# A change to a kernel

A Trainium2 kernel in raw Bass. Each change is traced through the code before it is run; then its result is given, and at the end why.

## The inputs

From the reference program:

~~~python
kernel_name = 'mk_gnn_resnorm_d4_gnn_r8_8fa63c'
~~~

The reference program's inputs, by name, type and shape:

~~~text
x: float32 [6250, 128]
src: int32 [106250]
dst: int32 [106250]
edge_attr_128: float32 [106250, 128]
edge_attr_16: float32 [106250, 16]
edge_attr_64: float32 [106250, 64]
L0_gnn_eps: float32 [4]
L0_gnn_W1: float32 [4, 128, 128]
L0_gnn_b1: float32 [4, 128]
L0_gnn_bn1_g: float32 [4, 128]
L0_gnn_bn1_b: float32 [4, 128]
L0_gnn_W2: float32 [4, 128, 128]
L0_gnn_b2: float32 [4, 128]
L0_gnn_bn2_g: float32 [4, 128]
L0_gnn_bn2_b: float32 [4, 128]
L0_gnn_obn_g: float32 [4, 128]
L0_gnn_obn_b: float32 [4, 128]
L0_gnn_ln_g: float32 [128]
L0_gnn_ln_b: float32 [128]
L0_gnn_fp_W1: float32 [128, 256]
L0_gnn_fp_b1: float32 [256]
L0_gnn_fp_ln1_g: float32 [256]
L0_gnn_fp_ln1_b: float32 [256]
L0_gnn_fp_W2: float32 [256, 128]
L0_gnn_fp_b2: float32 [128]
L0_gnn_fp_ln2_g: float32 [128]
L0_gnn_fp_ln2_b: float32 [128]
L1_gnn_W_S_w: float32 [128, 128]
L1_gnn_W_S_b: float32 [128]
L1_gnn_W_T_w: float32 [128, 128]
L1_gnn_W_T_b: float32 [128]
L1_gnn_T_w: float32 [128, 64]
L1_gnn_T_b: float32 [128]
L2_gnn_We: float32 [16, 128]
L2_gnn_be: float32 [128]
L2_gnn_W1: float32 [4, 128, 128]
L2_gnn_b1: float32 [4, 128]
L2_gnn_W2: float32 [4, 128, 128]
L2_gnn_b2: float32 [4, 128]
L2_gnn_gamma: float32 [4, 128]
L2_gnn_beta: float32 [4, 128]
L3_gnn_WQ: float32 [128, 128]
L3_gnn_WK: float32 [128, 128]
L3_gnn_WV: float32 [128, 128]
L3_gnn_WE: float32 [128, 128]
L3_gnn_bn_gamma: float32 [128]
L3_gnn_bn_beta: float32 [128]
~~~

## The kernel

This version passes the check below. Parts that the changes do not touch are left out, as marked.

~~~python
from contextlib import ExitStack
import numpy as np
import concourse.bass as bass
from concourse import mybir
F32, I32, U8, U16 = mybir.dt.float32, mybir.dt.int32, mybir.dt.uint8, mybir.dt.uint16
BF16 = mybir.dt.bfloat16
ALU, ACT = mybir.AluOpType, mybir.ActivationFunctionType
PE_E, DVE_E, SP_E = mybir.EngineType.PE, mybir.EngineType.DVE, mybir.EngineType.SP
ds = bass.ds
N, E, D = 6250, 106250, 128
P = 128
LAYERS = 4
# ... lines 13 to 19 left out
PER = 4
RING = 4
COLS = -(-E // (P * PER * RING)) * PER * RING
E_PAD = COLS * P
# ... lines 24 to 26 left out
BKT = NTILES + 1
# ... lines 28 to 30 left out
GROUPS = ((E + (UNIT - 1) * NTILES * NTILES) // UNIT + NTILES * (P - 1)) // P + 1
Q = 8
COPIES = 16
TRIPS = -(-GROUPS // (2 * Q)) * 2
GROUPS = TRIPS * Q
UNITS = GROUPS * P
SLOTS = UNITS * UNIT
SURE = E // GSLOTS
GCOLS = -(-GROUPS // P)
HB = 8
PIECES = 8
PGROUPS = GROUPS // PIECES
# ... lines 43 to 48 stand in the diff
SWEEPS = NBLK // SLOTS_PS
AX = A64 + 2
REC = 328
AT_EH, AT_EA, AT_A64, AT_META = 0, D, 2 * D, 2 * D + AX
MSG_W = UNIT * D
XT, HT, AC, NA, RE = range(5)
def weight_columns():
    at, where = 0, {}
    for name, width in (("w1", LAYERS * D), ("w2", LAYERS * D), ("v1", LAYERS * D), ("v2", LAYERS * D),
                        ("f1", 2 * D), ("f2", 2 * D), ("ws", D), ("wt", D), ("we", D), ("kv", 2 * D), ("q", D)):
        where[name] = at
        at += width
# ... lines 61 to 127 left out
class Chain:
    def __init__(self, eng, sem):
        self.eng, self.sem, self.n, self.base, self.k = eng, sem, 0, None, 0
    def mark(self, ins):
        ins.then_inc(self.sem, 1)
# ... lines 133 to 136 left out
    def wait(self):
        self.eng.wait_ge(self.sem, self.n if self.base is None else self.base + self.k)
    def link(self, ins):
        self.mark(ins)
        self.wait()
    def trip(self, i, per):
# ... lines 143 to 146 left out
def program(nc, A):
    ctx = ExitStack()
    with ctx:
        def sb(name, shape, dt=F32):
            return ctx.enter_context(nc.sbuf_tensor(name, shape, dt))
        def sem(name):
            return ctx.enter_context(nc.semaphore(name))
        def sems(name, n=RING):
            return [sem(f"{name}{k}") for k in range(n)]
        rec = nc.dram_tensor("rec", [SLOTS + GSLOTS, REC], F32).ap()
        pair_s = nc.dram_tensor("pair_s", [2 * UNITS, 2], I32).ap()
# ... lines 158 to 164 stand in the diff
        rec_units = rec.rearrange("(u j) w -> u (j w)", j=UNIT)
        rec_gpj = rec[0:SLOTS, :].rearrange("(g p j) w -> p g j w", p=P, j=UNIT)
        node_bytes = {w: node_row[w].bitcast(U8).ap() for w in "ds"}
        big = sb("big", [P, 5 * NODES_PAD])
        weights = sb("weights", [P, W_N])
        rows = sb("rows", [P, R_N])
        feats = sb("feats", [P, C_N])
        attr_w = sb("attr_w", [AX, D])
        node = {w: sb(f"node_{w}", [P, GROUPS * UNIT], U8) for w in "ds"}
        unit_at = {w: sb(f"unit_at_{w}", [P, GROUPS], I32) for w in "ds"}
        src_at = sb("src_at", [P, GROUPS * UNIT], I32)
        tile_at = sb("tile_at", [1, 4, GROUPS], I32)
        last_at = sb("last_at", [1, BKT], I32)
        gath = sb("gath", [P, Q, MSG_W])
# ... lines 179 to 182 left out
        iota = sb("iota", [P, P])
        part = sb("part", [P, 1])
        one = sb("one", [P, 1])
        ident = sb("ident", [P, P])
# ... lines 187 to 193 left out
        ps = ctx.enter_context(nc.psum_tensor("ps", [P, 8, 512], F32))
# ... lines 195 to 207 left out
        def part_of_big(shape, start=None):
            if start is not None:
                at[0] = start
            n = int(np.prod(shape[1:]))
            v = big[0:shape[0], at[0]:at[0] + n]
            at[0] += n
            assert at[0] <= 5 * NODES_PAD
            if len(shape) == 5:
                v = v.rearrange("p (a b c d) -> p a b c d", a=shape[1], b=shape[2], c=shape[3])
            elif len(shape) == 4:
                v = v.rearrange("p (a b c) -> p a b c", a=shape[1], b=shape[2])
            elif len(shape) == 3:
                v = v.rearrange("p (a b) -> p a b", a=shape[1])
            return v
        meta_e = part_of_big([P, COLS, 3], HT * NODES_PAD).bitcast(I32)
        tiles_of_e = part_of_big([P, 2, COLS])
        tile_f = {w: tiles_of_e[:, k, :] for k, w in enumerate("ds")}
        oh_e = part_of_big([P, RING * PER * BKT]).bitcast(BF16)\
            .rearrange("p (r t k b) -> p r t k b", r=RING, t=2, k=PER)
        prod = part_of_big([P, PER, 2, BKT])
        look = part_of_big([P, PER, 2])
        rank_e = part_of_big([P, PER])
        unit_i = part_of_big([P, PER]).bitcast(I32)
        same = part_of_big([P, PER, PER * P])
        earlier = part_of_big([P, PER * P])
        lower = earlier[:, (PER - 1) * P:]
        before = part_of_big([P, P])
        ones = part_of_big([P, P])
# ... lines 236 to 242 stand in the diff
        attr_t = part_of_big([P, RING, PER * P])
        a16_t = gath[0:A16_4, 0:RING, 0:P]
        key_i = {w: part_of_big([P, COLS]).bitcast(I32) for w in "ds"}
        key_f = part_of_big([P, COLS])
        assert at[0] <= 5 * NODES_PAD
        rec_r = part_of_big([P, RING, PER, REC], XT * NODES_PAD)
        bucket = part_of_big([P, COLS])
        assert at[0] <= HT * NODES_PAD
        small = gath[:, 4:8, :].rearrange("p a b -> p (a b)")
        sm_at = [0]
        def of_small(shape):
# ... lines 254 to 259 left out
        base_u = of_small([BKT, 2, BKT])
        quad, some, blank_f = (of_small([BKT, BKT]) for _ in range(3))
        groups_of = of_small([BKT, 2])
        start_of = of_small([BKT, 2])
        groups_b = of_small([BKT, 2, P])
        starts_row = of_small([P, 2, BKT])
        le = of_small([P, BKT])
        col_part = of_small([P, GCOLS])
        tiles_f = of_small([P, 2, GCOLS])
        last_f = of_small([1, BKT])
        trash_at = of_small([P, 1])
        blank_at = sb("blank_at", [BKT, BKT], I32)
# ... lines 272 to 278 stand in the diff
        pair = part_of_big([P, GROUPS, 2], AC * NODES_PAD).bitcast(I32)
        group_at = part_of_big([P, GROUPS]).bitcast(I32)
        pair_to = part_of_big([P, GROUPS]).bitcast(I32)
        pair_blank = row_b[:, 0:2, :].rearrange("p a b -> p (a b)")[:, 0:GROUPS * 8].bitcast(I32)\
            .rearrange("p (g w) -> p g w", w=2)
        att_re = part_of_big([P, Q // 2, UNIT * REC], RE * NODES_PAD)
        att_gath = gath[:, :, :].rearrange("p r f -> p (r f)")[:, 0:(Q // 2 - 1) * UNIT * REC]\
            .rearrange("p (r w) -> p r w", w=UNIT * REC)
        assert UNIT * REC <= R_AT["v_b2"]
        def att_slot(q):
            if q < Q // 2:
                return att_re[:, q, :]
            return att_gath[:, q - Q // 2, :] if q < Q - 1 else rows[:, 0:UNIT * REC]
        ea_r = part_of_big([P, Q, MSG_W], HT * NODES_PAD)
        kv_r = part_of_big([P, RING, PER, 2 * D], NA * NODES_PAD)
        eh_r = part_of_big([P, RING, PER, D])
# ... lines 295 to 297 left out
        sc_r = gath[:, 4:8, :].rearrange("p r (h d) -> p r h d", d=DH)
        hots = onehot[:, :, 0:UNIT * NT].rearrange("p r (k e) -> p r k e", e=NT)
        ea_kept = sem("ea_kept")
        stage_done = sem("stage_done")
        keys_in, vals_in, loaded = sem("keys_in"), sem("vals_in"), sem("loaded")
        consts, pool_step = sem("consts"), sem("pool_step")
        dve_chain, score_chain = sem("dve_chain"), sem("score_chain")
        blank_made, zeroed, tail_blank = sem("blank_made"), sem("zeroed"), sem("tail_blank")
        keys_made, keys_turned, keys_kept, keys_out = sem("keys_made"), sem("keys_turned"), sem("keys_kept"), sems("keys_out", 2)
        hist_hot, hist_read = sem("hist_hot"), sem("hist_read")
        table_step, table_sums = sem("table_step"), sem("table_sums")
        rows_made, rows_moved = sem("rows_made"), sem("rows_moved")
        last_blank, unit_blank = sem("last_blank"), sem("unit_blank")
# ... lines 311 to 316 stand in the diff
        pair_made, pair_out, rows_out, src_in = sem("pair_made"), sem("pair_out"), sem("rows_out"), sem("src_in")
        pair_in, words_made = sem("pair_in"), sem("words_made")
        stored, gathered, ea_in = (sems(k, Q) for k in ("stored", "gathered", "ea_in"))
        row_in = sems("row_in", 2 * Q // RING)
        row_hot, rows_mm, evicted = sem("row_hot"), sem("rows_mm"), sem("evicted")
        onehot_ready, seg_done, seg_added = sem("onehot_ready"), sem("seg_done"), sem("seg_added")
        msg_sum, msg_ready = sem("msg_sum"), sem("msg_ready")
        distances = sem("distances")
        attn_ready, score_ready, exp_done = sem("attn_ready"), sem("score_ready"), sem("exp_done")
        q_hot, q_rows = sem("q_hot"), sem("q_rows")
        kv_in, eh_in = sems("kv_in"), sems("eh_in")
        attn_hot, attn_sums = sem("attn_hot"), sem("attn_sums")
        q_row_in = sems("q_row_in", Q)
        hidden_full, hidden_free = sem("hidden_full"), sem("hidden_free")
        added = sem("added")
        ln_fifth = sem("ln_fifth")
        mm_full, mm_free = sem("mm_full"), sem("mm_free")
        act_blk = sem("act_blk")
        var_ready, std_ready = sem("var_ready"), sem("std_ready")
        stat_ready = sem("stat_ready")
        ln_part = sem("ln_part")
        io_done = sem("io_done")
        fifth_stored = sem("fifth_stored")
# ... lines 340 to 372 left out
        def tiles_of(engine, which, g, count_):
            return nc.values_load_multi_w_load_instructions(
                tile_at[0:1, which, ds(g, count_)], engines=[engine], min_val=0, max_val=NODES_PAD - P,
                skip_runtime_bounds_check_because="they are tile numbers times a width")[1]
# ... lines 377 to 379 left out
        unit_ring = gath[:, :, :].rearrange("p r (k f) -> p r k f", f=D)
# ... lines 381 to 385 left out
        def _(sp):
            def setup(n):
# ... lines 388 to 390 left out
                for dst, src in ((weights[:, :], A["weights"]), (feats[:, :], A["feats"]),
                                 (rows[:, :], A["rows"].partition_broadcast(P)),
# ... lines 393 to 396 left out
                sp.dma_start(rec_units[SURE * P:UNITS + P, :].rearrange("(g p) w -> p g w", p=P),
                             blank.rearrange("p j w -> p (j w)").unsqueeze(1)
                             .to_broadcast([P, GROUPS + 1 - SURE, UNIT * REC])).then_inc(tail_blank, 16)
# ... lines 400 to 403 left out
            def prepare():
                sp.wait_ge(rows_made, 1)
                with nc.allow_non_contiguous_dma(reason="a few hundred values"):
                    sp.dma_start(tile_row.rearrange("a k p -> p a k"), tiles_i[:, :, :]).then_inc(rows_moved, 16)
                sp.wait_ge(tail_blank, 16)
                with sp.Fori(0, BKT) as i:
                    c = sp.value_load(last_at[0:1, ds(i, 1)], min_val=0, max_val=UNITS - P)
                    sp.dma_start(rec_units[ds(c, P), :], blank.rearrange("p j w -> p (j w)")).then_inc(last_blank, 16)
                sp.wait_ge(rows_moved, 16)
                sp.dma_start(tile_at[:, :, :], tile_row.rearrange("a k p -> a (k p)")[:, 0:GROUPS].unsqueeze(0))\
                  .then_inc(rows_moved, 16)
            def scatter(n):
# ... lines 416 to 423 stand in the diff
                            sp.wait_ge(ranked, RING * i + q - RING + 1)
                            sp.wait_ge(turned, RING * i + q - RING + 1)
# ... lines 426 to 432 stand in the diff
                                         A["attr16_t"][:, ds(((i * RING + q) * PER + k) * P, P)]).then_inc(att_in[q], 16)
                rolled(sp, LOADS, trip)
                sp.wait_ge(rows_moved, 32)
                sp.wait_ge(zeroed, 16 * 2)
                sp.wait_ge(loaded, 16 * (5 + PER))
                for q in range(RING):
                    sp.wait_ge(rec_out[q], 16 * PER * LOADS)
                sp.nop(nofuse=True).then_inc(stage_done, 1)
            def metadata(n):
                for k in range(PIECES):
                    g = slice(k * PGROUPS, (k + 1) * PGROUPS)
# ... lines 444 to 489 left out
            def attn(n):
                def load_row(i, q):
                    sp.dma_start(row_b[:, q // RING, q % RING * GSLOTS:(q % RING + 1) * GSLOTS],
                                 node_bytes["d"][ds((i * Q + q) * GSLOTS, GSLOTS)].partition_broadcast(P))\
# ... lines 494 to 511 left out
        def _(pool):
            def setup(n):
                pool.iota(iota[:, :], [[1, P]], base=0, channel_multiplier=0,
                          allow_small_or_imprecise_dtypes=True).then_inc(consts, 1)
                pool.iota(part[:, :], [[0, 1]], base=0, channel_multiplier=1,
                          allow_small_or_imprecise_dtypes=True).then_inc(consts, 1)
                pool.memset(ident[:, :], 0.0).then_inc(pool_step, 1)
# ... lines 519 to 522 left out
                pool.affine_select(out=ident[:, :], in_=ident[:, :], compare_op=ALU.not_equal, fill=1.0, base=0,
# ... lines 524 to 528 left out
            def scatter(n):
# ... lines 530 to 536 left out
                def trip(i, first):
# ... lines 538 to 547 left out
                rolled(pool, LOADS, trip)
            def metadata(n):
                pool.iota(pair[:, :, 1], [[P, GROUPS]], base=0, channel_multiplier=1).then_inc(pool_step, 1)
                pool.iota(group_at, [[P, GROUPS]], base=0, channel_multiplier=0).then_inc(pool_step, 1)
# ... lines 552 to 558 left out
            def edges(n, way, l):
# ... lines 560 to 566 left out
                for g in range(GROUPS):
# ... lines 568 to 570 left out
                    pool.indirect_dma_start(
                        att_slot(q) if way == "attr" else gath[:, q, :], None, units,
                        bass.IndirectOffsetOnAxis(ap=unit_at[w][:, g:g + 1], axis=0)).then_inc(gathered[q], 16)
            def attn(n):
                for g in range(GROUPS):
                    q = g % RING
                    if g >= RING:
                        pool.wait_ge(attn_ready, g - RING + 1)
                    for k in range(PER):
                        pool.indirect_dma_start(
                            kv_r[:, q, k, :], None, table["kv"],
                            bass.IndirectOffsetOnAxis(ap=src_at[:, g * PER + k:g * PER + k + 1], axis=0))\
                            .then_inc(kv_in[q], 16)
            walk(pool, setup=setup, scatter=scatter, metadata=metadata, edges=edges, attn=attn)
        @block.tensor
# ... lines 586 to 597 stand in the diff
                    for r in range(2):
                        pe.wait_ge(hist_hot, 2 * i + r + 1)
                        for k in range(HB):
                            last = pe.matmul(ps[0:BKT, 0, 0:BKT], oh_h[:, r, 0, k, :], oh_h[:, r, 1, k, :],
                                             start=first and r == 0 and k == 0, stop=True, skip_group_check=True)
                        last.then_inc(hist_read, 1)
                rolled(pe, COLS // HB // 2, trip)
                pe.wait_ge(table_step, 1)
                pe.transpose(ps[0:BKT, 3, 0:BKT], hist_u[:, 0, :], ident[0:BKT, 0:BKT]).then_inc(table_sums, 1)
                pe.wait_ge(table_step, 2)
                for w in range(2):
                    pe.matmul(ps[:, 4, w * 64:w * 64 + BKT], groups_b[:, w, :], before[0:BKT, 0:BKT], start=True, stop=True)
                pe.matmul(ps[:, 4, 128:128 + BKT], groups_b[:, 0, :], ident[0:BKT, 0:BKT], start=True, stop=True)
                pe.matmul(ps[0:BKT, 5, 0:2], before[0:BKT, 0:BKT], groups_of[:, :], start=True, stop=True)\
                  .then_inc(table_sums, 1)
                pe.wait_ge(table_step, 3)
                pe.transpose(ps[0:BKT, 6, 0:BKT], base_u[:, 1, :], ident[0:BKT, 0:BKT]).then_inc(table_sums, 1)
# ... lines 615 to 620 stand in the diff
                        pe.wait_ge(pair_hot, g + 1)
                        pe.wait_ge(tab_kept, g + 1)
                        for k in range(PER):
                            last = pe.matmul(run, oh_e[:, q, 0, k, :], oh_e[:, q, 1, k, :], start=False, stop=True,
                                             skip_group_check=True)
                        last.then_inc(run_ready, 1)
                        pe.wait_ge(turned, g + 1)
                        if not (first and q < 2):
                            pe.wait_ge(looked, g - 1)
                        for k in range(PER):
                            last = pe.matmul(ps[:, 3 * r, k * 2 * BKT:(k + 1) * 2 * BKT], turned_e[:, r, k * P:(k + 1) * P],
                                             tab[:, r, :], start=True, stop=True)
                        last.then_inc(look_ready, 1)
                        pe.wait_ge(att_in[q], 16 * (1 + PER) * (i + 1))
                        if not first or q >= 2:
                            pe.wait_ge(rec_ready, g - 1)
                        for k in range(PER):
                            c = slice(k * P, (k + 1) * P)
# ... lines 639 to 645 stand in the diff
                base, laps_before = n["edges"] * GROUPS, n["edges"] * TRIPS
                def rows_of(i, first, last):
                    at_ = tiles_of(PE_E, nat_row, i * Q, Q)
                    for q in range(Q):
                        g, r = i * Q + q, q % RING
                        pe.wait_ge(row_hot, base + g + 1)
                        if not (first and q < RING):
                            pe.wait_ge(evicted, base + g - RING + 1)
                        for j in range(UNIT):
                            c = slice(j * P, (j + 1) * P)
                            ins = pe.matmul(ps[:, r, c], onehot[0:NT, r, c], big[0:NT, ds(at_[q] + NA * NODES_PAD, D)],
# ... lines 657 to 679 left out
            def attn(n):
# ... lines 681 to 686 left out
                def sums(g, q):
# ... lines 688 to 692 left out
                    for k in range(PER):
                        last = pe.matmul(ps[:, q, P:P + NT], gath[:, q, k * D:(k + 1) * D], hots[:, q, k, :],
# ... lines 695 to 730 left out
            def to_nat(n, src, dst):
                def one(j, s):
                    for k in range(2):
                        last = pe.transpose(ps[0:NT, s, k * D:(k + 1) * D], T(src)[:, j * BLK + k * NT:j * BLK + (k + 1) * NT],
                                            ident[:, :])
                    return last
                blocks(n, one, fixed=True)
            def to_t(n, src, w, off, dst):
                def one(j, s):
                    for k in range(2):
                        at_ = src * NODES_PAD + off + (2 * j + k) * w
                        last = pe.transpose(ps[:, s, k * NT:(k + 1) * NT],
                                            big[0:NT, at_:at_ + D],
                                            ident[0:NT, 0:NT])
# ... lines 745 to 759 left out
            def norm_out(n, src, dst, func, tab):
                def one(j, s):
                    for k in range(2):
                        last = pe.transpose(ps[0:NT, s, k * D:(k + 1) * D],
                                            T(XT)[:, j * BLK + k * NT:j * BLK + (k + 1) * NT], ident[:, :])
                    return last
                blocks(n, one, fixed=True, ready=lambda j: pe.wait_ge(added, n["norm_out"] * NBLK + j + 1))
            def layer_norm(n, b, w, g, h, relu, to, tab, have):
# ... lines 768 to 775 left out
                def one(j, s):
                    for k in range(2):
                        at_ = b * NODES_PAD + (2 * j + k) * w
                        last = pe.transpose(ps[:, s, k * NT:(k + 1) * NT], big[0:NT, at_:at_ + D], ident[0:NT, 0:NT])
# ... lines 780 to 792 left out
                        last = pe.matmul(ps[0:NT, s, k * D:(k + 1) * D],
                                         T(HT)[:, j * BLK + k * NT:j * BLK + (k + 1) * NT], weight("v2", l * D),
                                         start=True, stop=True)
                    return last
                hidden(0)
                blocks(n, one, fixed=True)
            walk(pe, buckets=buckets, scatter=scatter, edges=edges, attn=attn, linear=linear, to_nat=to_nat, to_t=to_t,
                 linear_nat=linear_nat, norm_linear=norm_linear, norm_out=norm_out, layer_norm=layer_norm, conv=conv)
        @block.scalar
        def _(act):
            def buckets(n):
                for b in range(-(-COLS // P)):
# ... lines 805 to 817 stand in the diff
                def keep_table(g, q, first):
                    act.wait_ge(run_ready, g + 1)
                    if not first:
                        act.wait_ge(look_ready, g - 1)
                    act.activation(tab[:, q % 2, 0:BKT], ps[0:BKT, 2, 0:BKT], ACT.Copy).then_inc(tab_kept, 1)
                def load_a64(g, q, trip):
                    if trip is not None:
                        act.wait_ge(rec_out[q], 16 * PER * trip)
                    act.dma_start(rec_r[:, q, :, AT_A64:AT_A64 + A64],
                                  A["attr64"].rearrange("(c p) w -> p c w", p=P)[:, ds(g * PER, PER), :])\
                       .then_inc(att2_in[q], 16)
                def evict(g, q):
                    act.wait_ge(rec_mm, g + 1)
                    r = q % 2
                    act.activation(rec_r[:, q, :, AT_EH:AT_EH + D], ps[:, 4 + r, :].rearrange("p (k f) -> p k f", f=D),
                                   ACT.Copy)
# ... lines 834 to 837 left out
                def trip(i, head, last):
# ... lines 839 to 848 left out
                trip(0, 0, False)
                trip(1, 1, False)
                with act.Fori(2, LOADS - 1) as i:
                    trip(i, 2, False)
                trip(LOADS - 1, 2, True)
                evict(RING * LOADS - 1, RING - 1)
            def edges(n, way, l):
                w = own[way][0]
                base, laps_before = n["edges"] * GROUPS, n["edges"] * TRIPS
                def load_rows(i, k, w=w):
                    act.dma_start(row_b[:, k, :],
                                  node_bytes[w][ds(i * (2 * Q * GSLOTS) + k * RING * GSLOTS, RING * GSLOTS)]
                                  .partition_broadcast(P)).then_inc(row_in[k], 16)
                def keep_rows(i, first, last):
                    for h in range(2):
                        for q in range(Q):
# ... lines 865 to 867 left out
                            act.activation(unit_ring[:, q, :, :], ps[:, q % RING, :].rearrange("p (k f) -> p k f", f=D),
                                           ACT.Copy).then_inc(evicted, 1)
# ... lines 870 to 880 left out
                if way == "msg":
                    with act.Fori(0, TRIPS) as i:
                        for q in range(Q):
                            act.wait_ge(msg_sum, n["edges", way] * GROUPS + Q * i + q + 1)
                            act.activation(gath[:, q, :], gath[:, q, :], ACT.Relu).then_inc(msg_ready, 1)
            def attn(n):
                def one_hots(g, q, wait):
                    if wait:
                        act.wait_ge(attn_sums, g - RING + 1)
                    for k in range(PER):
                        last = act.activation(hots[:, q, k, :], iota[:, 0:NT], ACT.Abs, scale=-1.0,
# ... lines 892 to 898 left out
                def lap(i, first, last):
                    for q in range(RING):
# ... lines 901 to 904 left out
                        act.activation(sc_r[:, q, :, :], heads[:, q, :].unsqueeze(2)
                                       .to_broadcast([P, PER * HEADS, DH]), ACT.Exp, scale=1.0 / DH ** 0.5)\
# ... lines 907 to 928 left out
            def to_nat(n, src, dst):
                evacuate(n, lambda j, s: act.activation(
                    big[0:NT, ds(dst * NODES_PAD + j * 2 * D, 2 * D)], ps[0:NT, s, 0:2 * D], ACT.Copy), True)
            def to_t(n, src, w, off, dst):
                evacuate(n, lambda j, s: act.activation(T(dst)[:, ds(j * BLK, BLK)], ps[:, s, 0:BLK], ACT.Copy), True)
# ... lines 934 to 955 left out
            def norm_out(n, src, dst, func, tab):
                base = n["blocks"] * NBLK
                def out(i):
                    for s in range(SLOTS_PS):
                        act.wait_ge(mm_full, base + SLOTS_PS * i + s + 1)
                        act.activation(big[0:NT, ds(NA * NODES_PAD + s * 2 * D + i * (SLOTS_PS * 2 * D), 2 * D)],
                                       ps[0:NT, s, 0:2 * D], ACT.Copy).then_inc(mm_free, 1)
# ... lines 963 to 974 left out
            def layer_norm(n, b, w, g, h, relu, to, tab, have):
# ... lines 976 to 978 left out
                def out(i):
# ... lines 980 to 985 left out
                    if to is not None:
                        for s in range(SLOTS_PS):
                            act.wait_ge(mm_full, base + SLOTS_PS * i + s + 1)
                            act.activation(T(to)[:, ds(s * BLK + i * (SLOTS_PS * BLK), BLK)], ps[:, s, 0:BLK],
                                           ACT.Copy).then_inc(mm_free, 1)
# ... lines 991 to 1029 left out
        def _(dve):
            ch, sch = Chain(dve, dve_chain), Chain(dve, score_chain)
            def setup(n):
# ... lines 1033 to 1040 left out
                dve.memset(pair_blank[:, :, 1], UNITS)
                ch.link(dve.tensor_scalar(trash_at, part[:, :], float(UNITS), None, ALU.add))
                dve.memset(blank[:, :, AT_META + 1:AT_META + 3].bitcast(I32), 255)
                dve.tensor_copy(blank[:, :, AT_META + 3].bitcast(I32), trash_at.to_broadcast([P, UNIT])).then_inc(blank_made, 1)
                dve.nop(nofuse=True).then_inc(stage_done, 1)
            def buckets(n):
                dve.wait_ge(keys_in, 32)
                for w in "ds":
                    t = tile_f[w]
                    ch.link(dve.tensor_copy(key_f, key_i[w]))
                    ch.link(dve.tensor_scalar(t, key_f, 1.0 / NT, -0.5 * (NT - 1) / NT, ALU.mult, ALU.add))
                    ch.link(dve.tensor_scalar(t, t, MAGIC, None, ALU.add))
# ... lines 1053 to 1059 stand in the diff
                            dve.wait_ge(hist_read, 2 * i + r - 1)
                        for k, w in enumerate("ds"):
                            last = dve.tensor_tensor(
                                oh_h[:, r, k, :, :], iota[:, 0:BKT].unsqueeze(1).to_broadcast([P, HB, BKT]),
                                tile_f[w][:, ds((2 * i + r) * HB, HB)].unsqueeze(2).to_broadcast([P, HB, BKT]), ALU.is_equal)
                        last.then_inc(hist_hot, 1)
                rolled(dve, COLS // HB // 2, trip)
                dve.wait_ge(hist_read, COLS // HB)
                u = hist_u[:, 0, :]
                ch.link(dve.tensor_scalar(u, ps[0:BKT, 0, 0:BKT], 1.0 / UNIT, 0.5 * (UNIT - 1) / UNIT, ALU.mult, ALU.add))
                ch.link(dve.tensor_scalar(u, u, MAGIC, None, ALU.add))
                dve.tensor_scalar(u, u, -MAGIC, None, ALU.add).then_inc(table_step, 1)
                dve.wait_ge(table_sums, 1)
                ch.link(dve.tensor_copy(hist_u[:, 1, :], ps[0:BKT, 3, 0:BKT]))
                for w in range(2):
                    ch.link(dve.tensor_tensor_scan(hist_in[:, w, :], ones[0:BKT, 0:BKT], hist_u[:, w, :], 0.0,
                                                   ALU.mult, ALU.add))
                ch.mark(dve.tensor_tensor(pre[:, :, :], hist_in[:, :, :], hist_u[:, :, :], ALU.subtract))
                ch.link(dve.tensor_scalar(groups_of[:, :], hist_in[:, :, BKT - 1], 1.0 / P, 0.5 * (P - 1) / P,
                                          ALU.mult, ALU.add))
                ch.link(dve.tensor_scalar(groups_of[:, :], groups_of[:, :], MAGIC, None, ALU.add))
                ch.link(dve.tensor_scalar(groups_of[:, :], groups_of[:, :], -MAGIC, None, ALU.add))
                for w in range(2):
                    last = dve.tensor_scalar(groups_b[:, w, :], ones[0:BKT, :], groups_of[:, w:w + 1], None, ALU.mult)
                last.then_inc(table_step, 1)
                dve.wait_ge(table_sums, 2)
                ch.link(dve.tensor_scalar(start_of[:, :], ps[0:BKT, 5, 0:2], float(P), None, ALU.mult))
                for w in range(2):
                    ch.link(dve.tensor_scalar(base_u[:, w, :], pre[:, w, :], start_of[:, w:w + 1], None, ALU.add))
                dve.tensor_scalar(quad[:, :], base_u[:, 0, :], float(UNIT), None, ALU.mult).then_inc(table_step, 1)
# ... lines 1090 to 1095 left out
                dve.tensor_scalar(tiles_i[:, 0:2, :], tiles_f[:, :, :], -1.0, float(NT), ALU.add, ALU.mult)
                ch.mark(dve.tensor_scalar(tiles_i[:, 2:4, :], tiles_f[:, :, :], -1.0, float(D), ALU.add, ALU.mult))
                ch.link(dve.tensor_tensor(last_f[:, :], starts_row[0:1, 0, :], ps[0:1, 4, 128:128 + BKT], ALU.add))
                ch.link(dve.tensor_scalar(last_f[:, :], last_f[:, :], -1.0, 0.0, ALU.add, ALU.max))
                dve.tensor_scalar(last_at[:, :], last_f[:, :], float(P), None, ALU.mult).then_inc(rows_made, 1)
                tr = trash_at[0:BKT, 0:1]
                ch.mark(dve.tensor_scalar(some[:, :], hist_u[:, 0, :], 1.0, None, ALU.min))
                ch.link(dve.scalar_tensor_tensor(blank_f[:, :], hist_u[:, 0, :], -1.0, base_u[:, 0, :], ALU.add, ALU.add))
                ch.link(dve.tensor_scalar(blank_f[:, :], blank_f[:, :], tr, None, ALU.subtract))
                ch.link(dve.tensor_tensor(blank_f[:, :], blank_f[:, :], some[:, :], ALU.mult))
                ch.mark(dve.tensor_scalar(blank_at[:, :], blank_f[:, :], tr, None, ALU.add))
                dve.wait_ge(table_sums, 3)
                for k in range(2):
                    last = dve.tensor_tensor(tab[:, k, BKT:2 * BKT], ps[0:BKT, 6, 0:BKT], base_u[:, 0, :], ALU.subtract)
                ch.link(last)
                dve.wait_ge(vals_in, 16)
                dve.tensor_copy(meta_e[:, :, 0], src_v).then_inc(stage_done, 1)
# ... lines 1113 to 1123 stand in the diff
                    dve.wait_ge(tile_in[q], 16 * (trip + 1))
                    if not fresh:
                        dve.wait_ge(look_ready, g - 1)
                    dve.tensor_scalar(turned_e[:, q % 2, :], tile_b[:, q, :], part[0:BKT, 0:1], None, ALU.is_equal)\
                       .then_inc(turned, 1)
                def lap(i, first, last_lap):
                    ch.trip(i, 4 * RING)
                    for q in range(RING):
                        g = i * RING + q
                        if first and q == 0:
                            hot(0, 0, True)
                            hot(1, 1, True)
                            turn(0, 0, 0, True)
                        if not (last_lap and q >= RING - 2):
# ... lines 1138 to 1146 stand in the diff
                        dve.wait_ge(look_ready, g + 1)
                        dve.tensor_tensor(prod, ps[:, 3 * (q % 2), 0:PER * 2 * BKT].rearrange("p (k t b) -> p k t b", k=PER, t=2),
                                          oh_e[:, q, 1, :, :].unsqueeze(2).to_broadcast([P, PER, 2, BKT]), ALU.mult)\
                           .then_inc(looked, 1)
                        dve.wait_ge(looked, g + 1)
                        ch.link(dve.tensor_reduce(look.rearrange("p k t -> p (k t)"), prod.rearrange("p k t b -> p (k t) b"),
                                                  mybir.AxisListType.X, ALU.add))
                        dve.wait_ge(ranked, g + 1)
                        if not first:
                            dve.wait_ge(rec_out[q], 16 * PER * i)
                        ch.link(dve.tensor_tensor(idx_ring[:, q, :], look[:, :, 0], rank_e[:, :], ALU.add))
                        ch.link(dve.tensor_single_scalar(unit_i[:, :], idx_ring[:, q, :], 2, ALU.arith_shift_right))
# ... lines 1159 to 1163 left out
            def metadata(n):
                pair_b = pair.rearrange("p g w -> p (g w)").bitcast(U8).rearrange("p (g w) -> p g w", w=8)
                for k in range(PIECES):
# ... lines 1167 to 1172 left out
                    ch.link(dve.scalar_tensor_tensor(pair_to[:, g], unit_at["d"][:, g], float(UNITS), group_at[:, g],
                                                     ALU.is_ge, ALU.mult))
# ... lines 1175 to 1182 left out
            def edges(n, way, l):
# ... lines 1184 to 1198 left out
                if way == "sum":
                    dve.tensor_scalar(T(AC), T(XT), eps1[:, l:l + 1], None, ALU.mult)
# ... lines 1201 to 1206 left out
                def one_hots(g, r, fresh):
                    if not fresh:
                        dve.wait_ge(seg_done, base + g - RING + 1)
                    dve.tensor_tensor(hots[:, r, :, :], iota[:, 0:NT].unsqueeze(1).to_broadcast([P, UNIT, NT]),
                                      node[w][:, ds(g * UNIT, UNIT)].unsqueeze(2).to_broadcast([P, UNIT, NT]),
                                      ALU.is_equal).then_inc(onehot_ready, 1)
                def message(i, q):
                    dve.wait_ge(gathered[q], 16 * (laps_before + i + 1))
                    dve.wait_ge(ea_in[q], 16 * (n["edges", way] * TRIPS + i + 1))
                    dve.tensor_tensor(gath[:, q, :], gath[:, q, :], ea_r[:, q, :], ALU.add).then_inc(msg_sum, 1)
# ... lines 1217 to 1231 left out
                if way == "msg":
                    dve.tensor_tensor(nat(NA), nat(NA), row(("v_b2", l)).unsqueeze(1).to_broadcast([NT, NTILES, D]),
# ... lines 1234 to 1251 left out
            def attn(n):
# ... lines 1253 to 1262 left out
                def quads(q):
                    return gath[:, q, :].rearrange("p (k f) -> p k f", f=D)
# ... lines 1265 to 1269 left out
                def times_q(g, trip, q):
                    dve.wait_ge(kv_in[q], 16 * PER * trip)
                    dve.wait_ge(q_rows, g + 1)
                    sch.mark(dve.tensor_tensor(quads(q), kv_r[:, q, :, 0:D],
                                               ps[:, 6 + q % 2, :].rearrange("p (k f) -> p k f", f=D), ALU.mult))
                def times_eh(trip, q):
                    dve.wait_ge(eh_in[q], 16 * trip)
                    sch.wait()
                    sch.mark(dve.tensor_tensor(quads(q), quads(q), eh_r[:, q, :, :], ALU.mult))
                def head_sums(q):
                    sch.wait()
                    sch.mark(dve.tensor_reduce(heads[:, q, :], gath[:, q, :].rearrange("p (h d) -> p h d", d=DH),
# ... lines 1282 to 1286 left out
                def times_scores(g, q):
                    dve.wait_ge(exp_done, g + 1)
                    sc = sc_r[:, q, :, :].rearrange("p (k h) d -> p k (h d)", k=PER)
                    dve.tensor_tensor(quads(q), kv_r[:, q, :, D:2 * D], sc, ALU.mult).then_inc(attn_ready, 1)
                def lap(i, first, last):
                    ch.trip(i, Q)
                    sch.trip(i, 3 * Q)
# ... lines 1294 to 1298 left out
                    for q in range(Q):
                        g, r, trip = i * Q + q, q % RING, i * (Q // RING) + q // RING + 1
                        times_q(g, trip, r)
                        if not (last and q >= Q - 2):
                            q_one_hots(i + (q + 2) // Q, (q + 2) % Q)
                        times_eh(trip, r)
# ... lines 1305 to 1323 left out
            def bn_finish(n, g, b):
# ... lines 1325 to 1328 left out
                ch.link(dve.tensor_tensor(scale[:, 0:1], mv[:, 1:2], feat(g), ALU.mult))
                ch.link(dve.tensor_tensor(mv[:, 0:1], mv[:, 0:1], scale[:, 0:1], ALU.mult))
                dve.tensor_tensor(shift[:, 0:1], feat(b), mv[:, 0:1], ALU.subtract).then_inc(stage_done, 1)
            def linear(n, terms, func, bias, dst, g, b):
                if g is None:
                    return
                with dve.Fori(0, NBLK) as j:
                    dve.wait_ge(mm_free, n["blocks"] * NBLK + j + 1)
                    ch.trip(j, 1)
# ... lines 1338 to 1342 left out
            def norm_apply(n, src, dst, func, then):
                with dve.Fori(0, NBLK) as j:
                    dve.wait_ge(act_blk, n["applied"] * NBLK + j + 1)
                    ch.trip(j, 1)
# ... lines 1347 to 1350 left out
            def norm_linear(n, src, mid, w, bias, g, b):
                base = n["blocks"] * NBLK
                with dve.Fori(0, SWEEPS) as i:
                    ch.trip(i, SLOTS_PS)
# ... lines 1355 to 1368 left out
            def conv(n, l):
                base = n["blocks"] * NBLK
                with dve.Fori(0, SWEEPS) as i:
                    ch.trip(i, 2 * SLOTS_PS)
# ... lines 1373 to 1384 left out
            def linear_nat(n, terms, w, bias, dst, tab):
                base = n["blocks"] * NBLK
                with dve.Fori(0, SWEEPS) as i:
                    for s in range(SLOTS_PS):
# ... lines 1389 to 1393 left out
                        else:
                            ins = dve.tensor_tensor(d.rearrange("p (t w) -> p t w", w=w),
                                                    p_.rearrange("p (t w) -> p t w", w=w),
                                                    row(bias, w).unsqueeze(1).to_broadcast([NT, 2, w]), ALU.add)
# ... lines 1398 to 1401 left out
            def layer_norm(n, b, w, g, h, relu, to, tab, have):
                if not have:
                    with dve.Fori(0, 5) as i:
                        ch.trip(i, NTILES // 5)
# ... lines 1406 to 1415 left out
                ch.mark(dve.tensor_scalar(sq, sq, 1.0 / w, None, ALU.mult))
                ch.link(dve.scalar_tensor_tensor(dif, dif, 0.25, dif, ALU.mult, ALU.mult))
# ... lines 1418 to 1421 left out
                dve.scalar_tensor_tensor(shift[0:NT, :], tot, -0.5, scale[0:NT, :], ALU.mult, ALU.mult)\
                   .then_inc(stat_ready, 1)
                k = NTILES // 5
                for i in range(5):
# ... lines 1426 to 1429 left out
                    ch.link(dve.tensor_tensor(x, x, row(g, w).unsqueeze(1).to_broadcast([NT, k, w]), ALU.mult))
                    last = dve.tensor_tensor(x, x, row(h, w).unsqueeze(1).to_broadcast([NT, k, w]), ALU.add)
# ... lines 1432 to 1443 left out
            def attend(n):
                ch.link(dve.tensor_scalar(T(HT), T(HT), ATTN_EPS, None, ALU.add))
                ch.link(dve.reciprocal(T(HT), T(HT)))
                ch.link(dve.tensor_tensor(T(AC), T(AC), T(HT), ALU.mult))
                ch.link(dve.tensor_tensor(T(AC), T(AC), T(XT), ALU.add))
                with dve.Fori(0, NBLK) as j:
                    ch.trip(j, 1)
# ... lines 1451 to 1459 left out
def kernel(**inputs):
# ... lines 1461 to 1465 left out
    def padded(a, fill):
        full = np.full(E_PAD, fill, a.dtype)
        full[:E] = a
        return np.ascontiguousarray(full.reshape(COLS, P).T)
    def rows_padded(a):
        full = np.zeros((E_PAD, a.shape[1]), a.dtype)
# ... lines 1472 to 1478 left out
    attr16 = np.zeros((A16 + 1, E_PAD), np.float32)
# ... lines 1480 to 1503 left out
    A = {k: nc.dram_tensor(f"in_{k}", v.shape, mybir.dt.from_np(v.dtype), kind="ExternalInput").ap()
         for k, v in arrays.items()}
    A["out"] = nc.dram_tensor("out", (N, D), F32, kind="ExternalOutput").ap()
# ... lines 1507 to 1509 left out
~~~

## The check

Each version is built for the chip and then run in the instruction-level simulator with its race detector on. The run must end, and the outputs must be finite and agree with the reference within bounds. A version can fail by a data race, a semaphore race, a deadlock, NaN or inf, wrong values, a read of memory that it has not written, or a refusal by the build. The simulator fills memory that was never written with NaN and refuses most reads of bytes that still belong to an earlier tile.

## Change 1, to the kernel above

~~~diff
--- before.py
+++ after.py
@@ -43,6 +43,7 @@
 ATRIPS = GROUPS // RING
 assert E_PAD - E <= GSLOTS and GROUPS % PIECES == 0 and GROUPS % RING == 0 and TILES * P // NT == NTILES
 MAGIC = 12582912.0
+KEY_D = 64.0
 BLK = 2 * NT
 NBLK = N // BLK
 SLOTS_PS = 5
@@ -158,7 +159,7 @@
         node_row = {w: nc.dram_tensor(f"node_row_{w}", [UNITS], I32) for w in "ds"}
         msg_units = nc.dram_tensor("msg_units", [UNITS + P, MSG_W], F32).ap()
         tile_row = nc.dram_tensor("tile_row", [4, GCOLS, P], I32).ap()
-        key_row = nc.dram_tensor("key_row", [E_PAD], U16).ap()
+        key_row = nc.dram_tensor("key_row", [2, E_PAD], BF16).ap()
         dst_tile_row = nc.dram_tensor("dst_tile_row", [E_PAD], U8).ap()
         ea_units = nc.dram_tensor("ea_units", [UNITS, MSG_W], F32).ap()
         table = {"out": A["out"], "kv": nc.dram_tensor("kv_table", [N, 2 * D], F32).ap()}
@@ -236,7 +237,8 @@
         tab = part_of_big([BKT, 2, 2 * BKT])
         turned_e = part_of_big([BKT, 2, PER * P])
         tile_b = part_of_big([BKT, RING, PER * P // 4]).bitcast(U8)
-        key_b = part_of_big([P, RING, PER * P // 2]).bitcast(U16)
+        key_r = part_of_big([2, RING, PER * P // 2]).bitcast(BF16)
+        key_w = part_of_big([2, P // 2]).bitcast(BF16)
         a16_w = part_of_big([A16_4, PER, D])
         assert at[0] <= NA * NODES_PAD
         blank = part_of_big([P, UNIT, REC], RE * NODES_PAD)
@@ -272,7 +274,7 @@
         tiles_i = sb("tiles_i", [P, 4, GCOLS], I32)
         oh_h = onehot[:, :, :].rearrange("p a b -> p (a b)")[:, 0:2 * 2 * HB * BKT]\
             .rearrange("p (r t k b) -> p r t k b", r=2, t=2, k=HB)
-        keys_t = gath[:, 0, 0:P].bitcast(U16).rearrange("p (b e) -> p b e", b=2)
+        keys_t = gath[:, 0, 256:256 + 2 * P].bitcast(BF16).rearrange("p (b t e) -> p b t e", b=2, t=2)
         dst_tiles_t = gath[:, 0, P:P + P // 2].bitcast(U8).rearrange("p (b e) -> p b e", b=2)
         src_v = gath[:, 1:3, :].rearrange("p a b -> p (a b)")[:, 0:COLS].bitcast(I32)
         meta_in = part_of_big([P, GROUPS, UNIT, 4], HT * NODES_PAD).bitcast(I32)
@@ -311,6 +313,7 @@
         pair_hot, turned, ranked = (sem(k) for k in ("pair_hot", "turned", "ranked"))
         run_ready, tab_kept, look_ready, looked = (sem(k) for k in ("run_ready", "tab_kept", "look_ready", "looked"))
         placed, rec_mm, rec_ready = sem("placed"), sem("rec_mm"), sem("rec_ready")
+        keys_spread = sem("keys_spread")
         att_in, att2_in, key_in, rec_out = sems("att_in"), sems("att2_in"), sems("key_in"), sems("rec_out")
         tile_in = sems("tile_in")
         meta_loaded = sems("meta_loaded", PIECES)
@@ -416,8 +419,8 @@
                 prepare()
                 for k in range(PER):
                     sp.dma_start(a16_w[k * (A16 + 1):(k + 1) * (A16 + 1), k, :], A["ea_w"]).then_inc(loaded, 16)
-                sp.wait_ge(keys_out[0], 32 * 4)
-                sp.wait_ge(keys_out[1], 32 * 3)
+                sp.wait_ge(keys_out[0], 48 * 4)
+                sp.wait_ge(keys_out[1], 48 * 3)
                 def trip(i, first):
                     for q in range(RING):
                         if not first:
@@ -426,7 +429,7 @@
                             sp.wait_ge(rec_mm, RING * i + q - RING + 1)
                         cols = ds((i * RING + q) * PER * P, PER * P)
                         sp.dma_start(tile_b[:, q, :], dst_tile_row[cols].partition_broadcast(BKT)).then_inc(tile_in[q], 16)
-                        sp.dma_start(key_b[:, q, :], key_row[cols].partition_broadcast(P)).then_inc(key_in[q], 16)
+                        sp.dma_start(key_r[:, q, :], key_row[:, cols]).then_inc(key_in[q], 16)
                         sp.dma_start(attr_t[:, q, :], A["attr128_t"][:, cols]).then_inc(att_in[q], 16)
                         for k in range(PER):
                             sp.dma_start(a16_t[k * (A16 + 1):(k + 1) * (A16 + 1), q, :],
@@ -586,12 +589,12 @@
         def _(pe):
             run = ps[0:BKT, 2, 0:BKT]
             def buckets(n):
-                pe.wait_ge(keys_made, 1)
+                pe.wait_ge(keys_made, 2)
                 for b in range(-(-COLS // P)):
                     w = min(P, COLS - b * P)
                     if b >= 2:
                         pe.wait_ge(keys_kept, b - 1)
-                    pe.transpose(ps[0:w, 1 + b % 2, 0:P], bucket[:, b * P:b * P + w], ident[:, :])
+                    pe.transpose(ps[0:w, 1 + b % 2, 0:P], tile_f["s"][:, b * P:b * P + w], ident[:, :])
                     pe.transpose(ps[0:w, 1 + b % 2, P:2 * P], tile_f["d"][:, b * P:b * P + w], ident[:, :])\
                       .then_inc(keys_turned, 1)
                 def trip(i, first):
@@ -615,6 +618,11 @@
                 pe.wait_ge(keys_kept, -(-COLS // P))
                 pe.matmul(run, ident[0:BKT, 0:BKT], quad[:, :], start=True, stop=True).then_inc(run_ready, 1)
             def scatter(n):
+                def keys(g, q, trip, fresh):
+                    pe.wait_ge(key_in[q], 16 * (trip + 1))
+                    if not fresh:
+                        pe.wait_ge(ranked, g)
+                    pe.matmul(ps[:, 1, :], key_w, key_r[:, q, :], start=True, stop=True).then_inc(keys_spread, 1)
                 def lap(i, first, last_lap):
                     for q in range(RING):
                         g, r = RING * i + q, q % 2
@@ -639,7 +647,10 @@
                             pe.matmul(ps[:, 4 + r, c], attr_t[:, q, c], weight("we"), start=True, stop=True)
                         pe.matmul(ps[:, 6 + r, :], a16_t[:, q, :], a16_w.rearrange("p k d -> p (k d)"), start=True, stop=True)\
                           .then_inc(rec_mm, 1)
+                        if not (last_lap and q == RING - 1):
+                            keys(g + 1, (q + 1) % RING, i + (q + 1) // RING, False)
                 pe.wait_ge(loaded, 16 * (5 + PER))
+                keys(0, 0, 0, True)
                 laps(pe, LOADS, lap)
             def edges(n, way, l):
                 _, nat_row, _, _ = own[way]
@@ -805,13 +816,15 @@
                     w = min(P, COLS - b * P)
                     act.wait_ge(keys_turned, b + 1)
                     if b >= 2:
-                        act.wait_ge(keys_out[b % 2], 32 * (b // 2))
-                    act.activation(keys_t[0:w, b % 2, :], ps[0:w, 1 + b % 2, 0:P], ACT.Copy)
+                        act.wait_ge(keys_out[b % 2], 48 * (b // 2))
+                    act.activation(keys_t[0:w, b % 2, 0, :], ps[0:w, 1 + b % 2, P:2 * P], ACT.Copy)
+                    act.activation(keys_t[0:w, b % 2, 1, :], ps[0:w, 1 + b % 2, 0:P], ACT.Copy)
                     act.activation(dst_tiles_t[0:w, b % 2, :], ps[0:w, 1 + b % 2, P:2 * P], ACT.Copy).then_inc(keys_kept, 1)
                     act.wait_ge(keys_kept, b + 1)
                     cols = slice(b * P * P, b * P * P + w * P)
-                    act.dma_start(key_row[cols].rearrange("(c p) -> c p", p=P), keys_t[0:w, b % 2, :])\
-                       .then_inc(keys_out[b % 2], 16)
+                    for t in range(2):
+                        act.dma_start(key_row[t, cols].rearrange("(c p) -> c p", p=P), keys_t[0:w, b % 2, t, :])\
+                           .then_inc(keys_out[b % 2], 16)
                     act.dma_start(dst_tile_row[cols].rearrange("(c p) -> c p", p=P), dst_tiles_t[0:w, b % 2, :])\
                        .then_inc(keys_out[b % 2], 16)
             def scatter(n):
@@ -1053,7 +1066,9 @@
                     ch.link(dve.tensor_scalar(t, t, -MAGIC, None, ALU.add))
                     ch.link(dve.scalar_tensor_tensor(meta_e[:, :, 2 if w == "d" else 1], t, -float(NT), key_f,
                                                      ALU.mult, ALU.add))
-                dve.scalar_tensor_tensor(bucket, tile_f["d"], 64.0, tile_f["s"], ALU.mult, ALU.add).then_inc(keys_made, 1)
+                dve.scalar_tensor_tensor(bucket, tile_f["d"], KEY_D, tile_f["s"], ALU.mult, ALU.add).then_inc(keys_made, 1)
+                ch.link(dve.memset(key_w, 1.0))
+                dve.memset(key_w[0:1, :], KEY_D).then_inc(keys_made, 1)
                 def trip(i, first):
                     for r in range(2):
                         if not first:
@@ -1113,11 +1128,14 @@
             def scatter(n):
                 dve.wait_ge(loaded, 16 * (5 + PER))
                 ch.link(dve.tensor_scalar(eps1[:, :], rows[:, R_AT["eps"]:R_AT["eps"] + LAYERS], 1.0, None, ALU.add))
+                numbers = ps[:, 2, P:P + BKT]
+                dve.wait_ge(run_ready, 1)
+                ch.link(dve.tensor_copy(numbers, iota[:, 0:BKT]))
                 def hot(g, q, fresh):
                     if not fresh:
                         dve.wait_ge(run_ready, g - RING + 2)
                     dve.tensor_tensor(oh_e[:, q, :, :, :],
-                                      iota[:, 0:BKT].unsqueeze(1).unsqueeze(1).to_broadcast([P, 2, PER, BKT]),
+                                      numbers.unsqueeze(1).unsqueeze(1).to_broadcast([P, 2, PER, BKT]),
                                       tiles_of_e[:, :, ds(g * PER, PER)].unsqueeze(3).to_broadcast([P, 2, PER, BKT]),
                                       ALU.is_equal).then_inc(pair_hot, 1)
                 def turn(g, q, trip, fresh):
@@ -1138,9 +1156,9 @@
                             hot(g + 2, (q + 2) % RING, first and q < 2)
                         if not (last_lap and q == RING - 1):
                             turn(g + 1, (q + 1) % RING, i + (q + 1) // RING, first and q == 0)
-                        dve.wait_ge(key_in[q], 16 * (i + 1))
+                        dve.wait_ge(keys_spread, g + 1)
                         for k in range(PER):
-                            last = dve.scalar_tensor_tensor(same[:, k, 0:(k + 1) * P], key_b[:, q, 0:(k + 1) * P],
+                            last = dve.scalar_tensor_tensor(same[:, k, 0:(k + 1) * P], ps[:, 1, 0:(k + 1) * P],
                                                             bucket[:, ds(g * PER + k, 1)], earlier[:, (PER - 1 - k) * P:],
                                                             ALU.is_equal, ALU.mult, accum_out=rank_e[:, k:k + 1])
                         last.then_inc(ranked, 1)
~~~

### Trace

1. The diff, hunk by hunk.
- `KEY_D = 64.0`: a new constant.
- `key_row` becomes `[2, E_PAD]` BF16 in DRAM.
- `key_b` is replaced by `key_r` `[2, RING, 512]` bf16 and `key_w` `[2, 128]` bf16, both in `big`.
- `keys_t` moves to `gath[:, 0, 256:512]`, as bf16 `[p, 2, 2, 128]`.
- New semaphore `keys_spread`.
- SP: `keys_out` waits 48·4 and 48·3; the load fills `key_r[:, q, :]` from `key_row[:, cols]`.
- PE `buckets`: waits `keys_made` 2; transposes `tile_f["s"]` instead of `bucket`.
- PE `scatter`: `keys()` matmul into bank 1, once before the laps and once after each group but the last.
- ACT `buckets`: two bf16 copies, three DMAs per block, waits 48·(b//2).
- DVE `buckets`: two memsets of `key_w`, second `keys_made` increment.
- DVE `scatter`: `numbers = ps[:, 2, P:P + BKT]`, written once and read by `hot`.
- DVE rank: waits `keys_spread`, reads `ps[:, 1, ...]`.

2. Sizes. COLS = ceil(106250/2048)·16 = 832, so there are 7 key blocks, the last with w = 64. The `rec_out` wait `16 * PER * LOADS` and `g = RING * i + q` give LOADS = 832/16 = 52, 208 groups. NT and NTILES are defined in lines left out; `NTILES // 5` and `N // (2 * NT)` fit NT = 125, BKT = 51.

3. `keys_out` counts. Each block now issues 2 + 1 DMAs, 48 per block. Slot 0 takes b = 0, 2, 4, 6 (48·4), slot 1 takes b = 1, 3, 5 (48·3). At b = 2 ACT waits 48·1 on slot 0, all of block 0; at b = 6 it waits 144. The counts match the DMAs issued.

4. `keys_t` placement. `gath[:, 0, 256:512]` is 256 fp32 = 512 bf16 = 2·2·128. `dst_tiles_t` holds columns 128:192, `src_v` holds slots 1:3, so they are disjoint. `a16_t` covers columns 0:128 only. The DMAs out of `keys_t` follow `act.wait_ge(keys_kept, b + 1)`, whose increment sits on the last of the three activations. PE reuses bank `1 + b % 2` only after `keys_kept >= b - 1`.

5. Values of the key. Row 0 of `key_row` takes columns `P:2 * P` (the transposed `tile_f["d"]`), row 1 takes `tile_f["s"]`. `key_w` is 1.0 everywhere, then 64.0 on partition 0, with `ch.link` between the memsets. The matmul gives 64·d + s on all 128 partitions. Tile numbers below 64 are exact in bf16, and the fp32 sum equals `bucket`. The output is 512 fp32, one bank. PE has passed `keys_made >= 2` before any `keys()`, so `key_w` is written. Both increments come from DVE in order.

6. Bank 1 in `scatter`. Other PE users there are bank 2 (`run`), banks 0 and 3 (`3 * r`), banks 4 to 7. `keys(0, ...)` follows `pe.wait_ge(keys_kept, -(-COLS // P))`, so ACT's reads of bank 1 are done. `keys(g + 1, ...)` waits `ranked >= g + 1`, the last rank instruction of group g. DVE reads after `keys_spread >= g + 1`. For g = 207 no further `keys` is issued, total 208. The rank instruction has one PSUM tensor input, `ps[:, 1, ...]`, which the Trainium skill, PSUM — Partial Sum Buffer, allows. SP refills `key_r[:, q, :]` after `ranked >= RING * i + q - RING + 1`, which follows that group's `keys_spread`. Bank 1 is ordered both ways.

7. A cycle of waits? `keys(g + 1)` needs `ranked >= g + 1`. DVE's rank of g needs `hot(g + 2)` (`run_ready >= g`), `turn(g + 1)` (`look_ready >= g`) and `keys_spread >= g + 1`, all from PE work of group g − 1 or earlier. `key_in` for g + 1 needs `rec_mm >= g - 2`, earlier again. The waits resolve.

8. `numbers` shares bank 2 with `run = ps[0:BKT, 2, 0:BKT]`. Columns 128:179 against 0:51, partitions 0:128 against 0:51: quadrants 0 and 1 are common. The Trainium skill, PSUM — Partial Sum Buffer, states that two engines on one bank and quadrant collide even at disjoint columns, and even read against read. Every DVE access to `numbers` must therefore be ordered against PE's writes of `run` and ACT's reads of it.

9. The write. `dve.wait_ge(run_ready, 1)` orders `tensor_copy(numbers, ...)` after the seeding matmul `pe.matmul(run, ident..., quad...)`. The same value releases `keep_table(0, ...)`: `act.wait_ge(run_ready, g + 1)` and then `act.activation(tab[...], ps[0:BKT, 2, 0:BKT], ACT.Copy)`. Does anything put one before the other? With `first` true ACT waits on nothing else in `keep_table`, and DVE does not wait on `tab_kept`. The call of `keep_table(0, ...)` is left out. By the printed lines ACT's read of bank 2 and DVE's write to bank 2 are unordered.

10. The reads, first trips. DVE issues `hot(0, 0, True)` then `hot(1, 1, True)`, with no wait since both are fresh. `hot(0)` raises `pair_hot` to 1. PE, at g = 0, waits `pair_hot >= 1` and `tab_kept >= 1`, then writes `run` four times. `hot(1)` reads `numbers` in bank 2 and is ordered with those matmuls in neither direction: PE does not need `pair_hot >= 2` until g = 1, and `hot(1)` has no wait. `hot(2)` and `hot(3)` are fresh as well (`first and q < 2`).

11. A middle trip, g = 100. `hot(102)` waits `run_ready >= 100`, meaning the run matmuls of group 98 are complete (group g raises it to g + 2). The preceding DVE waits give `look_ready >= 100`, after group 99's run matmuls. PE's run matmuls of group 100 need `pair_hot >= 101` and `tab_kept >= 101`, neither of which involves `hot(102)`. ACT's `keep_table(100)` reads bank 2 once `run_ready >= 101`, also free of `hot(102)`. So in every lap DVE's read of bank 2 is unordered against a PE write and an ACT read of it. The wait in `hot` guards the `oh_e` slot only; before the change the operand was `iota` in SBUF.

12. Remaining points. The `start=False` run matmuls touch columns 0:51 only, and the bank's clearing matmul precedes the copy, so the data in `numbers` stays intact. Its write is fp32, a legal PSUM dtype. `part_of_big` counts columns: `key_r` takes 1024 as `key_b` did, and `key_w` adds 64 before `assert at[0] <= NA * NODES_PAD`; the total cannot be formed since lines are left out.

13. Weighing. Counts, layouts, values and bank 1 close. The bank 2 sharing in steps 9 to 11 has no ordering line and is present on every schedule, from the first group of `scatter`. The bytes are disjoint, so the finding rests on the bank rule. A failed space assert would come earlier but has no printed support. The forecast is a data race reported as a PSUM bank conflict on bank 2.

Verdict before the run: it fails with a data race (chance of passing: 10 in 100).

### Result

The version failed with a data race.

~~~text
PsumBankConflict: PSUM bank conflict (core 0): DVE WRITE(ps) and the earlier Activation READ(ps) both use PSUM bank 2, partitions 0-31, and nothing orders them: the earlier instruction is Activation instruction #43 and engine DVE is only synchronized with Activation instructions through #39.
Prior Instruction I-27220 : ACT Activation wait:S[run_ready]>=1 out=[dt.float32@big_set+14744:[[32640, 51], [1, 51]]] in=[dt.float32@ps_set+1024:[[4096, 51], [1, 51]], 0, 1, 0] func=ActivationFunctionType.Copy  update:S[tab_kept]++1
Current Instruction I-34270 : DVE TensorCopy wait:S[run_ready]>=1 out=[dt.float32@ps_set+1152:[[4096, 128], [1, 51]]] in=[dt.float32@iota_set:[[128, 128], [1, 51]]]  update:S[dve_chain]++1
~~~

## Trying a fix

Step 9 found this: DVE's copy into `numbers` and Activation #43, `keep_table(0)`, share bank 2 after `run_ready` 1; DVE knows Activation only through #39. Steps 10 and 11 add the reads. The repair needs ordered banks: 0 and 3, columns 408:459, are ordered by `look_ready` and `turned`.

~~~diff
--- before.py
+++ after.py
@@ -1129,12 +1129,12 @@
                 dve.wait_ge(loaded, 16 * (5 + PER))
                 ch.link(dve.tensor_scalar(eps1[:, :], rows[:, R_AT["eps"]:R_AT["eps"] + LAYERS], 1.0, None, ALU.add))
-                numbers = ps[:, 2, P:P + BKT]
-                dve.wait_ge(run_ready, 1)
-                ch.link(dve.tensor_copy(numbers, iota[:, 0:BKT]))
+                numbers = [ps[:, 3 * k, PER * 2 * BKT:(PER * 2 + 1) * BKT] for k in range(2)]
+                for k in range(2):
+                    ch.link(dve.tensor_copy(numbers[k], iota[:, 0:BKT]))
                 def hot(g, q, fresh):
                     if not fresh:
                         dve.wait_ge(run_ready, g - RING + 2)
                     dve.tensor_tensor(oh_e[:, q, :, :, :],
-                                      numbers.unsqueeze(1).unsqueeze(1).to_broadcast([P, 2, PER, BKT]),
+                                      numbers[(q + 1) % 2].unsqueeze(1).unsqueeze(1).to_broadcast([P, 2, PER, BKT]),
                                       tiles_of_e[:, :, ds(g * PER, PER)].unsqueeze(3).to_broadcast([P, 2, PER, BKT]),
                                       ALU.is_equal).then_inc(pair_hot, 1)
~~~

`hot(g + 2)` reads the bank of groups g - 1 and g + 1. DVE has passed `look_ready >= g`, and PE writes that bank again only after `turn(g + 1)`, issued behind the read. Both copies precede `turn(0)`. Columns end at 459 of 512, and `start=True` clears bits, not data. The remaining risk is a PSUM check on the retained columns, or a fault that the early stop hid; both look smaller than the closed ordering. Chance of passing: 84 in 100.

The patched version passed the check.

The run confirms that the simulator accepts both copies and every `hot` read in banks 0 and 3, and that values survive the `start=True` look matmuls there; the patched version was not run on a chip. It cures the fault, steps 10 and 11 included: the printed waits order each pair. No wait on another engine is added and `numbers` stays in PSUM, at the price of a second copy with its own `ch.link`. Dropping `dve.wait_ge(run_ready, 1)` was not tested alone.

## Why change 1 failed

The deciding rule comes from the Trainium skill, PSUM — Partial Sum Buffer: two engines must be kept apart by bank and quadrant, whatever the columns. In the passing kernel bank 2 had only PE and ACT in `scatter`, ordered by `run_ready` and `tab_kept`. On a chip, that page says an overlap raises `PSUM_COLLISION` and mostly hands the reader wrong data, so the harm is real whenever the two overlap in time.

The trace in hindsight. Step 8 set the rule and step 9 named the exact pair. Step 9 rested on the left-out call of `keep_table(0, ...)`; the message settles that nothing there orders the pair. Step 2 inferred BKT = 51 without seeing the left-out definitions of NT and NTILES, and the message's `[1, 51]` confirms it. The space assert left open in step 12 held, since the version built. The second fault, in steps 10 and 11, was never reported by a run, because the first stopped it; in the patched version `hot` no longer reads bank 2. That version keeps the bank 1 scheme of step 6, which passed in the simulator only.

To carry over. When a change places a new operand in spare columns of a PSUM bank already in use, list every engine's access to that bank and quadrant and find the waits, direct or through a chain, that order each pair of accesses by two different engines. Two engines released by the same semaphore value are not ordered with each other by that wait.
